# Loading and splitting the large stage-A weights during the first batch's prologue, with the raw weights staged in SBUF that later tensors reuse

A Trainium2 kernel in raw Bass, reviewed for correctness before it was run.

## The reference

~~~python
import numpy as np
import jax
import jax.numpy as jnp
def _softmax(x, axis=-1):
    return jax.nn.softmax(x, axis=axis)
def _gelu(x):
    return jax.nn.gelu(x, approximate=True)
def _silu(x):
    return jax.nn.silu(x)
def _sigmoid(x):
    return jax.nn.sigmoid(x)
def _layernorm(x, axis=-1, eps=1e-05):
    m = jnp.mean(x, axis=axis, keepdims=True)
    v = jnp.var(x, axis=axis, keepdims=True)
    return (x - m) / jnp.sqrt(v + eps)
def _scatter_add(tgt, idx, src, axis=0):
    return tgt.at[idx].add(src)
def _segment_sum(src, seg, n):
    return jax.ops.segment_sum(src, seg, n)
kernel_name = 'mk_xattn_seq_d2_seqx_r4_5b17e3'
def setup_inputs(seed: int=0):
    np.random.seed(seed)
    _w = jnp.asarray
    def _rec_inputs():
        import jax
        import jax.numpy as jnp
        _rk = jax.random.key(seed)
        x = -0.0003929 + 0.9999 * jax.random.normal(jax.random.fold_in(_rk, 1), (16, 256, 512), jnp.float32)
        _lenS = 256 - jax.random.randint(jax.random.fold_in(_rk, 7), (16,), 0, max(1, 256 // 4) + 1, jnp.int32)
        _lenS2 = 256 - jax.random.randint(jax.random.fold_in(_rk, 8), (16,), 0, max(1, 256 // 4) + 1, jnp.int32)
        _ctx_2048P = jax.random.normal(jax.random.fold_in(_rk, 11), (16, 16, 512), jnp.float32)
        _ctx_2048c = jax.random.dirichlet(jax.random.fold_in(_rk, 511), 0.3 * jnp.ones((16,), jnp.float32), (16, 256))
        _ctx_2048t = jnp.einsum('bsk,bkd->bsd', _ctx_2048c, _ctx_2048P)
        _ctx_2048t = _ctx_2048t * jax.lax.rsqrt(jnp.mean(jnp.square(_ctx_2048t)) + 1e-12) * 0.953939
        ctx_2048 = 2.81802e-05 + 1.00001 * (_ctx_2048t + 0.3 * jax.random.normal(jax.random.fold_in(_rk, 611), (16, 256, 512), jnp.float32))
        _validS = jnp.arange(256)[None, :] < _lenS[:, None]
        _validS2 = jnp.arange(256)[None, :] < _lenS2[:, None]
        _causal = jnp.tril(jnp.ones((256, 256), dtype=bool))
        mask_BxS2_ik0 = jnp.where(jnp.broadcast_to(_validS2[:, :], (16, 256)), 0, 1).astype(jnp.int32)
        return (x, ctx_2048, mask_BxS2_ik0)
    x, ctx_2048, mask_BxS2_ik0 = _rec_inputs()
    def _L0_xattn_setup():
        import jax, jax.numpy as jnp
        import numpy as np
        B, C1, C2, N = (8, 256, 256, 512)
        D = C2 // 8
        key = jax.random.key(seed)
        ks = jax.random.split(key, 8)
        s1 = 1.0 / np.sqrt(C1)
        s2 = 1.0 / np.sqrt(C2)
        return {'x1': jax.random.normal(ks[0], (B, C1, N), jnp.float32), 'x2': jax.random.normal(ks[1], (B, C2, N), jnp.float32), 'Wq': jax.random.uniform(ks[2], (D, C1), jnp.float32, -s1, s1), 'bq': jax.random.uniform(ks[3], (D,), jnp.float32, -s1, s1), 'Wk': jax.random.uniform(ks[4], (D, C2), jnp.float32, -s2, s2), 'bk': jax.random.uniform(ks[5], (D,), jnp.float32, -s2, s2), 'Wv': jax.random.uniform(ks[6], (C1, C2), jnp.float32, -s2, s2), 'bv': jax.random.uniform(ks[7], (C1,), jnp.float32, -s2, s2)}
    _L0_xattn_all = _L0_xattn_setup()
    _L0_xattn_in = {k: v for k, v in _L0_xattn_all.items() if k in ('Wq', 'bq', 'Wk', 'bk', 'Wv', 'bv')}
    del _L0_xattn_all
    def _L1_xattn_setup():
        import jax, jax.numpy as jnp
        import numpy as np
        B, P, K, H, NH = (4, 512, 64, 512, 16)
        DH = H // NH
        EPS = 1e-06
        def rmsnorm(x, w):
            var = jnp.mean(jnp.square(x), axis=-1, keepdims=True)
            return x * jax.lax.rsqrt(var + EPS) * w
        key = jax.random.key(seed)
        ks = jax.random.split(key, 12)
        s = 0.02
        return {'x': jax.random.normal(ks[0], (B, P, H), jnp.float32), 'latents': jax.random.normal(ks[1], (B, K, H), jnp.float32), 'attention_mask': jax.random.randint(ks[2], (B, P), 0, 2, jnp.int32), 'q_w': s * jax.random.normal(ks[3], (H, H), jnp.float32), 'q_b': jnp.zeros((H,), jnp.float32), 'kv_w': s * jax.random.normal(ks[4], (H, 2 * H), jnp.float32), 'kv_b': jnp.zeros((2 * H,), jnp.float32), 'out_w': s * jax.random.normal(ks[5], (H, H), jnp.float32), 'out_b': jnp.zeros((H,), jnp.float32), 'postnorm_w': jnp.ones((H,), jnp.float32), 'mlp_w1': s * jax.random.normal(ks[6], (H, 4 * H), jnp.float32), 'mlp_b1': jnp.zeros((4 * H,), jnp.float32), 'mlp_w2': s * jax.random.normal(ks[7], (4 * H, H), jnp.float32), 'mlp_b2': jnp.zeros((H,), jnp.float32)}
    _L1_xattn_all = _L1_xattn_setup()
    _L1_xattn_in = {k: v for k, v in _L1_xattn_all.items() if k in ('q_w', 'q_b', 'kv_w', 'kv_b', 'out_w', 'out_b', 'postnorm_w', 'mlp_w1', 'mlp_b1', 'mlp_w2', 'mlp_b2')}
    del _L1_xattn_all
    return {'x': x, 'ctx_2048': ctx_2048, 'mask_BxS2_ik0': mask_BxS2_ik0, 'L0_xattn_Wq': _L0_xattn_in['Wq'], 'L0_xattn_bq': _L0_xattn_in['bq'], 'L0_xattn_Wk': _L0_xattn_in['Wk'], 'L0_xattn_bk': _L0_xattn_in['bk'], 'L0_xattn_Wv': _L0_xattn_in['Wv'], 'L0_xattn_bv': _L0_xattn_in['bv'], 'L1_xattn_q_w': _L1_xattn_in['q_w'], 'L1_xattn_q_b': _L1_xattn_in['q_b'], 'L1_xattn_kv_w': _L1_xattn_in['kv_w'], 'L1_xattn_kv_b': _L1_xattn_in['kv_b'], 'L1_xattn_out_w': _L1_xattn_in['out_w'], 'L1_xattn_out_b': _L1_xattn_in['out_b'], 'L1_xattn_postnorm_w': _L1_xattn_in['postnorm_w'], 'L1_xattn_mlp_w1': _L1_xattn_in['mlp_w1'], 'L1_xattn_mlp_b1': _L1_xattn_in['mlp_b1'], 'L1_xattn_mlp_w2': _L1_xattn_in['mlp_w2'], 'L1_xattn_mlp_b2': _L1_xattn_in['mlp_b2']}
def reference(x, ctx_2048, mask_BxS2_ik0, L0_xattn_Wq, L0_xattn_bq, L0_xattn_Wk, L0_xattn_bk, L0_xattn_Wv, L0_xattn_bv, L1_xattn_q_w, L1_xattn_q_b, L1_xattn_kv_w, L1_xattn_kv_b, L1_xattn_out_w, L1_xattn_out_b, L1_xattn_postnorm_w, L1_xattn_mlp_w1, L1_xattn_mlp_b1, L1_xattn_mlp_w2, L1_xattn_mlp_b2):
    import jax
    import jax.numpy as jnp
    def _L0_xattn_ref(x1, x2, Wq, bq, Wk, bk, Wv, bv):
        import jax, jax.numpy as jnp
        import numpy as np
        B, C1, C2, N = (8, 256, 256, 512)
        D = C2 // 8
        q = jnp.einsum('bcn,dc->bnd', x1, Wq) + bq
        k = jnp.einsum('bcn,dc->bdn', x2, Wk) + bk[:, None]
        v = jnp.einsum('bcn,dc->bdn', x2, Wv) + bv[:, None]
        attn = jax.nn.softmax(jnp.einsum('bnd,bdm->bnm', q, k), axis=2)
        attn_out = jnp.einsum('bcm,bnm->bcn', v, attn)
        return attn_out + x1
    def _L1_xattn_ref(x, latents, attention_mask, q_w, q_b, kv_w, kv_b, out_w, out_b, postnorm_w, mlp_w1, mlp_b1, mlp_w2, mlp_b2):
        import jax, jax.numpy as jnp
        import numpy as np
        B, P, K, H, NH = (4, 512, 64, 512, 16)
        DH = H // NH
        EPS = 1e-06
        def rmsnorm(x, w):
            var = jnp.mean(jnp.square(x), axis=-1, keepdims=True)
            return x * jax.lax.rsqrt(var + EPS) * w
        b, p, _ = x.shape
        k_len = latents.shape[1]
        residual = latents
        h = jnp.concatenate([x, latents], axis=1)
        q = (latents @ q_w + q_b).reshape(b, k_len, NH, DH)
        kv = (h @ kv_w + kv_b).reshape(b, p + k_len, NH, DH, 2)
        kmat, v = (kv[..., 0], kv[..., 1])
        attn = jnp.einsum('bkhd,bnhd->bhkn', q, kmat) / DH
        full_mask = jnp.concatenate([attention_mask.astype(bool), jnp.ones((b, k_len), bool)], axis=-1)
        attn = jnp.where(full_mask[:, None, None, :], attn, -jnp.inf)
        attn = jax.nn.softmax(attn.astype(jnp.float32), axis=-1).astype(q.dtype)
        attn_out = jnp.einsum('bhkn,bnhd->bkhd', attn, v).reshape(b, k_len, H)
        attn_out = attn_out @ out_w + out_b + residual
        out = rmsnorm(attn_out, postnorm_w)
        out = jax.nn.gelu(out @ mlp_w1 + mlp_b1) @ mlp_w2 + mlp_b2
        return out + residual
    x = _L0_xattn_ref(x, ctx_2048, L0_xattn_Wq, L0_xattn_bq, L0_xattn_Wk, L0_xattn_bk, L0_xattn_Wv, L0_xattn_bv)
    x = _L1_xattn_ref(ctx_2048, x, mask_BxS2_ik0, L1_xattn_q_w, L1_xattn_q_b, L1_xattn_kv_w, L1_xattn_kv_b, L1_xattn_out_w, L1_xattn_out_b, L1_xattn_postnorm_w, L1_xattn_mlp_w1, L1_xattn_mlp_b1, L1_xattn_mlp_w2, L1_xattn_mlp_b2)
    return x
_drawn_inputs = setup_inputs
def setup_inputs(seed=0):
    import zlib
    import numpy as np
    out = dict(_drawn_inputs(seed))
    spreads = {'L1_xattn_q_b': (0.0, 0.8),
     'L1_xattn_kv_b': (0.0, 0.8),
     'L1_xattn_out_b': (0.0, 1.912),
     'L1_xattn_postnorm_w': (1.0, 0.2),
     'L1_xattn_mlp_b1': (0.0, 0.1),
     'L1_xattn_mlp_b2': (0.0, 0.1)}
    factors = {'L0_xattn_bk': 64.0, 'L1_xattn_q_w': 8.0, 'L1_xattn_kv_w': 8.0, 'L1_xattn_out_w': 5.733}
    for name, (base, spread) in spreads.items():
        noise = np.random.default_rng([zlib.crc32(name.encode()), seed]).standard_normal(out[name].shape)
        drawn = base * np.exp(spread * noise) if base else spread * noise
        out[name] = jnp.asarray(drawn.astype(out[name].dtype))
    for name, factor in factors.items():
        out[name] = (out[name] * factor).astype(out[name].dtype)
    return out
~~~

## The kernel before

This version passed the check below.

Parts that the change does not touch are left out, as marked.

~~~python
from contextlib import ExitStack
import numpy as np
import concourse.bass as bass
from concourse import mybir
F32 = mybir.dt.float32
F32R = mybir.dt.float32r
F16 = mybir.dt.float16
BF16 = mybir.dt.bfloat16
I32 = mybir.dt.int32
ALU = mybir.AluOpType
ACT = mybir.ActivationFunctionType
AX = mybir.AxisListType
P = 128
B, C, N = 16, 256, 512
H, D = 16, 32
HQ = 4
QUARTERS = H // HQ
HC = N // P
TB = 2 * C // P
QB = C // P
SW = 3 * D + 1
VW = 3 * D
UNITS = H * QB
MASKED = -float(2 ** 126)
F = 4 * N
FB = F // P
GROUP, RING = 2, 3
GROUPS = FB // GROUP
TILES = B * C // N
TT = N // P
EPS = 1e-6
FILL = {s: [] for s in range(UNITS)}
# ... lines 33 to 64 left out
ORDER = [name for s in range(UNITS) for name in FILL[s]]
OUT = {"aT0", "aT1", "o0", "o1", "<o0", "<o1"}
PREV = OUT | {"res"}
NEXT = {n for n in ORDER if n.strip("<") in ("mask", "split0", "split1", "Q0", "Q1", "Ks00", "Ks01") or
        n.strip("<")[0] in "zncl" or n.strip("<")[:-1] in ("KV0", "V0") or (n[:2] == "Qs" and int(n[2]) < 6)}
Z_USES = [n for n in ORDER if n[0] in "zao"]
Z_V = [n for n in Z_USES if n[1] != "S"]
Z_HI = [n for n in Z_USES if n[0] == "a" or n[:2] in ("zq", "zk", "zv", "zT")]
ON_SCALAR = {"Qs1", "Qs3", "Qs5", "Qs7", "Ks01", "Ks03", "Ks11", "Ks13", "Ks21", "Ks23", "Ks31", "Ks33"}
P_USES = [(n, "A" if n in ON_SCALAR else "V")
          for part in (True, False) for n in ORDER if n[0] in "clQK" and (n in NEXT) == part]
P_N = len(P_USES)
P_IDX = {name: i for i, (name, _) in enumerate(P_USES)}
P_DRAINER = dict(P_USES)
P_DRAINS = {e: [name for name, d in P_USES if d == e] for e in "VA"}
P_HI = ["cT0", "cT1", "lT0", "lT1"]
TMPS = [n for n, _ in P_USES if n in ("Q0", "Q1") or n[:2] == "KV"]
LAST_STEP = 10
def upto(names, name):
    return names.index(name) + 1
def after(engine, semaphore, value):
    if not isinstance(value, int) or value > 0:
        engine.wait_ge(semaphore, value)
def load_weights(nc, stage, wts, raws, consts):
    with ExitStack() as ctx:
        stages = [ctx.enter_context(nc.sbuf_tensor(f"{stage}_stage{i}", list(hi.shape), F32))
                  for i, (hi, lo, src, scale) in enumerate(wts)]
        raw_loaded = [ctx.enter_context(nc.semaphore(f"{stage}_raw_loaded{i}")) for i in range(len(wts))]
        consts_loaded = ctx.enter_context(nc.semaphore(f"{stage}_consts_loaded"))
        hi_ready = ctx.enter_context(nc.semaphore(f"{stage}_w_hi_ready"))
        lo_ready = ctx.enter_context(nc.semaphore(f"{stage}_w_lo_ready"))
        with nc.Block() as block:
            @block.sync
            def _(sp):
                for dst, src in consts:
                    sp.dma_start(dst, src).then_inc(consts_loaded, 16)
                for st, (hi, lo, src, scale), s in zip(stages, wts, raw_loaded):
                    sp.dma_start(st[:], src).then_inc(s, 16)
            @block.scalar
            def _(act):
                act.wait_ge(consts_loaded, 16 * len(consts))
                for i, (st, (hi, lo, src, scale)) in enumerate(zip(stages, wts)):
                    act.wait_ge(raw_loaded[i], 16)
                    act.activation(hi[:], st[:], ACT.Identity, scale=scale).then_inc(hi_ready, 1)
            @block.vector
            def _(dve):
                dve.wait_ge(consts_loaded, 16 * len(consts))
                for i, (st, (hi, lo, src, scale)) in enumerate(zip(stages, wts)):
                    dve.wait_ge(hi_ready, i + 1)
                    dve.scalar_tensor_tensor(out=lo[:], in0=st[:], scalar=scale, in1=hi[:].bitcast(F32),
                                             op0=ALU.mult, op1=ALU.subtract).then_inc(lo_ready, 1)
                raws(dve, consts_loaded, 16 * len(consts))
def build(nc, x, ctx_in, mask, wq3, bq3, wk3, bk3, wvT, bv, q_w, q_b, kv_w, kv_b, out_w, out_b,
          post_w, w1, b1, w2, b2, ident, out):
    lat_dram = nc.dram_tensor("lat_scratch", [B * C, N], F32, kind="Internal").ap()
    mid_dram = nc.dram_tensor("mid_scratch", [B * C, N], F32, kind="Internal").ap()
    with ExitStack() as both:
        ssq = both.enter_context(nc.sbuf_tensor("ssq", [P, B * QB], F32))
        rms = both.enter_context(nc.sbuf_tensor("rms", [P, B * QB], F32))
        idn = both.enter_context(nc.sbuf_tensor("idn", [P, P], F32))
        stage_a(nc, x, ctx_in, mask, wq3, bq3, wk3, bk3, wvT, bv, q_w, q_b, kv_w, kv_b, out_w, out_b,
                ident, lat_dram, mid_dram, ssq, idn)
        stage_b(nc, post_w, w1, b1, w2, b2, lat_dram, mid_dram, ssq, rms, idn, out)
def stage_a(nc, x, ctx_in, mask, wq3, bq3, wk3, bk3, wvT, bv, q_w, q_b, kv_w, kv_b, out_w, out_b,
            ident, lat_dram, mid_dram, ssq, idn):
    with ExitStack() as ctx:
        def sb(name, shape, dt=F32):
            return ctx.enter_context(nc.sbuf_tensor(name, shape, dt))
        def sem(name):
            return ctx.enter_context(nc.semaphore(name))
        def pair(name, shape):
            return sb(name + "_hi", shape, F32R), sb(name + "_lo", shape, F32R)
        wq_t, wk_t, wv_t = pair("wq_t", [P, QB, 3 * D]), pair("wk_t", [P, QB, 3 * D]), pair("wv_t", [P, QB, C])
        qw, kvw, ow = pair("qw", [P, HC, N]), pair("kvw", [P, HC, 2 * N]), pair("ow", [P, HC, N])
        idr = sb("idr", [P, P], F32R)
        bq = sb("bq", [3 * D, 1])
        bk = sb("bk", [3 * D, 1])
        bvc = sb("bvc", [P, QB])
        qb_row = sb("qb_row", [P, N])
        kvb_row = sb("kvb_row", [P, 2 * N])
        ob_row = sb("ob_row", [P, N])
        def chunks(w):
            return w.rearrange("(c p) m -> p c m", p=P)
        ones_col = sb("ones_col", [P, 1])
        ready = sem("setup_done")
        def raws(dve, sem_, value):
            dve.memset(ones_col[:], 1.0).then_inc(ready, 1)
            dve.wait_ge(sem_, value)
            dve.tensor_copy(idr[:], idn[:]).then_inc(ready, 1)
            dve.tensor_scalar(qb_row[:], qb_row[:], 1.0 / D, None, ALU.mult).then_inc(ready, 1)
            dve.wait_ge(ready, 3)
        load_weights(
            nc, "a",
            [(*wq_t, chunks(wq3), 1.0), (*wk_t, chunks(wk3), 1.0), (*wv_t, chunks(wvT), 1.0),
             (*qw, chunks(q_w), 1.0 / D), (*kvw, chunks(kv_w), 1.0), (*ow, chunks(out_w), 1.0)],
            raws,
            [(idn[:], ident), (bq[:], bq3), (bk[:], bk3), (bvc[:], bv),
             (qb_row[:], q_b.partition_broadcast(P)), (kvb_row[:], kv_b.partition_broadcast(P)),
             (ob_row[:], out_b.partition_broadcast(P))])
        x_raw = sb("x_raw", [P, QB, N])
        ctx_raw = sb("ctx_raw", [P, QB, N])
        mask_raw = sb("mask_raw", [P, QB], I32)
        mask_bias = sb("mask_bias", [P, TB])
        turn = pair("turn", [P, QB * N])
        x_s = [t[:, :].rearrange("p (c n) -> p c n", c=QB) for t in turn]
        vT_s = [t[:, :].rearrange("p (m c) -> p m c", m=HC) for t in turn]
        aT_s = [t[:, :].rearrange("p (c q) -> p c q", c=HC) for t in turn]
        ctx_s = pair("ctx_s", [P, QB, N])
        p0 = sb("p0", [P, 2, N])
        q_region = sb("q_region", [P, QB * H * SW], F32R)
        q_tok = q_region[:, :].rearrange("p (q h s) -> p q h s", q=QB, h=H)
        q0_stack = q_region[0:3 * D, 0:N]
        k0_stack = q_region[0:3 * D, N:2 * N]
        pT0 = [q_region[:, 2 * N + i * HC * 256:2 * N + (i + 1) * HC * 256].rearrange("p (m n) -> p m n", m=HC)
               for i in range(2)] if 2 * N + 2 * HC * 256 <= QB * H * SW else None
        lat = sb("lat", [P, QB, N])
        lat_b = sb("lat_b", [P, QB, N])
        hT = pair("hT", [P, HC, TB * P])
        q_stack = sb("q_stack", [SW, H, C], F32R)
        k_tok = sb("k_tok", [P, TB, HQ, SW], F32R)
        k_stack = sb("k_stack", [SW, 2, HQ, TB * P], F32R)
        tmp = sb("tmp", [P, 2, N])
        vs = sb("vs", [P, 2, TB, HQ, VW], BF16)
        prob = sb("prob", [P, 2, TB * P])
        pT_hi = sb("pT_hi", [P, 2, TB, P], F16)
        pT_lo = sb("pT_lo", [P, 2, TB, P], F16)
        attn = sb("attn", [P, QB, N])
        o_sum = sb("o_sum", [P, 4, D])
        nmax0, sum0, rec0 = sb("nmax0", [P, HC]), sb("sum0", [P, HC]), sb("rec0", [P, HC])
        nmax, sums, rec = sb("nmax", [P, UNITS]), sb("sums", [P, UNITS]), sb("rec", [P, 4])
        ps = [ctx.enter_context(nc.psum_tensor(f"bank{i}", [P, N], F32)) for i in range(8)]
        bank_s, bank_t, bank_p, bank_o, bank_0 = ps[0:2], ps[2:4], ps[4:6], ps[6], ps[7]
        loaded = sem("inputs_loaded")
        split_hi, split_lo = sem("split_hi"), sem("split_lo")
        z_filled, z_hi, z_drained = sem("z_filled"), sem("z_hi"), sem("z_drained_v")
        l0_max, l0_exp, l0_rec, l0_norm = sem("l0_max"), sem("l0_exp"), sem("l0_rec"), sem("l0_norm")
        lat_stored, lat_b_ready, mask_ready = sem("lat_stored"), sem("lat_b_ready"), sem("mask_ready")
        p_filled, p_hi = sem("p_filled"), sem("p_hi")
        p_drained = {"V": sem("p_drained_v"), "A": sem("p_drained_a")}
        tmp_hi, vals_hi, stacked, tmp_used, g_step = (sem("tmp_hi"), sem("vals_hi"), sem("stacked"), sem("tmp_used"),
                                                      sem("g_step"))
        s_filled, s_max, s_exp = sem("s_filled"), sem("s_max"), sem("s_exp")
        t_filled, t_hi, t_lo = sem("t_filled"), sem("t_hi"), sem("t_lo")
        av_filled, o_summed, o_ready = sem("av_filled"), sem("o_summed"), sem("o_ready")
        res_loaded = sem("res_loaded_a")
        mid_stored, squared, g_rec, zero_ready = sem("mid_stored"), sem("squared"), sem("g_rec"), sem("zero_ready")
        SPLIT3 = ((0, 0), (1, 0), (0, 1))
        def z_at(it, prev, more, uses, name):
            def n(p, m):
                return sum(u in PREV for u in uses) * p + sum(u not in PREV for u in uses) * m
            if isinstance(it, int):
                base = sum(n(i > 0, i < B - 1) for i in range(-1, it))
            else:
                base = n(0, 1) * 2 + (it - 1) * n(1, 1)
            live = [u for u in uses if (prev if u in PREV else more)]
            return base + (upto(live, name) if name else 0)
        def p_at(b, name):
            return b * P_N + P_IDX[name] + 1
        def p_dr(b, name):
            d = P_DRAINER[name]
            return p_drained[d], b * len(P_DRAINS[d]) + upto(P_DRAINS[d], name)
        def p_bank(name):
            return bank_p[P_IDX[name] % 2]
        def run(engine, step, fill, late=(), rest=None):
            def fills(names, b, prev, cur, more):
                for name in names:
                    if name in PREV and prev:
                        fill(name, b - 1, b, prev, more)
                    elif name in NEXT and more:
                        fill(name, b + 1, b, prev, more)
                    elif name not in PREV and name not in NEXT and cur:
                        fill(name, b, b, prev, more)
            def iteration(b, prev, cur, more, steps=UNITS):
                for s in range(steps):
                    step(b, s, prev, cur, more)
                    if s > 0:
                        fills([n for n in FILL[s - 1] if n in late], b, prev, cur, more)
                    if rest:
                        rest(b, s, prev, cur, more)
                    fills([n for n in FILL[s] if n not in late], b, prev, cur, more)
            fills([n for n in ORDER if n in NEXT], -1, False, False, True)
            iteration(0, False, True, True)
            with engine.Fori(1, B - 1) as b:
                iteration(b, True, True, True)
            iteration(B - 1, True, True, False)
            iteration(B, True, False, False, LAST_STEP)
        block = ctx.enter_context(nc.Block())
        @block.sync
        def _(sp):
            def load(b):
                sp.dma_start(ctx_raw[:], ctx_in[b].rearrange("(t p) n -> p t n", p=P)).then_inc(loaded, 16)
                sp.dma_start(x_raw[:], x[b].rearrange("(t p) n -> p t n", p=P)).then_inc(loaded, 16)
                sp.dma_start(mask_raw[:], mask[b]).then_inc(loaded, 16)
            def store_latents(n, it, prev):
                sp.wait_ge(z_drained, z_at(it, prev, True, Z_V, "zA1"))
                sp.dma_start(lat_dram.rearrange("(b t p) n -> b p t n", p=P, t=QB)[n], lat[:]).then_inc(lat_stored, 16)
            def residual(n):
                sp.wait_ge(lat_stored, 16 * n + 16)
                after(sp, squared, 16 * n)
                after(sp, mid_stored, 16 * n)
                sp.dma_start(lat_b[:], lat_dram.rearrange("(b t p) n -> b p t n", p=P, t=QB)[n]).then_inc(res_loaded, 16)
            def store_mid(n, it, more):
                sp.wait_ge(z_drained, z_at(it, True, more, Z_V, "o1"))
                sp.dma_start(mid_dram.rearrange("(b t p) n -> b p t n", p=P, t=QB)[n], lat_b[:]).then_inc(mid_stored, 16)
            def load_next(n):
                sp.wait_ge(p_filled, p_at(n - 1, "lT0"))
                load(n)
            load(0)
            store_latents(0, -1, False)
            load_next(1)
            store_latents(1, 0, False)
            load_next(2)
            with sp.Fori(1, B - 2) as b:
                residual(b - 1)
                store_mid(b - 1, b, True)
                store_latents(b + 1, b, True)
                load_next(b + 2)
            residual(B - 3)
            store_mid(B - 3, B - 2, True)
            store_latents(B - 1, B - 2, True)
            residual(B - 2)
            store_mid(B - 2, B - 1, False)
            residual(B - 1)
            store_mid(B - 1, B, False)
            sp.wait_ge(lat_stored, 16 * B)
            sp.wait_ge(mid_stored, 16 * B)
        @block.tensor
        def _(pe):
            def halves(name):
                return (0,) if name[0] == "<" else (1,) if "<" + name in ORDER else (0, 1)
            def z_free(n, it, prev, more, name):
                last = ([u for u in Z_USES[:Z_USES.index(name.strip("<"))] if (prev if u in PREV else more)] or [""])[-1]
                if last[1:2] == "S":
                    pe.wait_ge(l0_exp, n * HC + int(last[2]) + 1)
                else:
                    after(pe, z_drained, z_at(it, prev, more, Z_V, last))
            def l0_project(w, src):
                for i, (wp, mp) in enumerate(SPLIT3):
                    for c in range(QB):
# ... lines 304 to 350 left out
            def p_free(b, name):
# ... lines 352 to 355 left out
                else:
                    pe.wait_ge(*p_dr(b, P_USES[i - 2][0]))
            def turn(bank, src, blk):
                for hc in range(HC):
                    mm = pe.transpose(bank[:, hc * P:(hc + 1) * P], src[:, blk, hc * P:(hc + 1) * P], idn[:])
                return mm
            def project(bank, o, src, t, w, first):
                for i, (wp, mp) in enumerate(SPLIT3):
                    for hc in range(HC):
# ... lines 365 to 368 left out
            def l1_fill(b, it, prev, more, name):
# ... lines 370 to 373 left out
                if name[1] == "T":
                    if name == "lT0":
                        pe.wait_ge(z_drained, z_at(it, prev, more, Z_V, "zA1"))
                    mm = turn(bank, ctx_raw if name[0] == "c" else lat, int(name[2]))
                elif name in ("Q0", "Q1"):
# ... lines 379 to 382 left out
                elif name[:2] == "Qs":
                    i = int(name[2])
                    if i == 0:
                        pe.wait_ge(stacked, b * len(TMPS) + 2)
                    for j in range(4):
                        mm = pe.transpose(bank[0:SW, j * P:(j + 1) * P].bitcast(F32R),
# ... lines 389 to 393 left out
                else:
                    q, i = int(name[2]), int(name[3])
                    if i == 0:
                        pe.wait_ge(stacked, b * len(TMPS) + upto(TMPS, f"KV{q}1"))
                    for t in range(TB):
                        mm = pe.transpose(bank[0:SW, t * P:(t + 1) * P].bitcast(F32R), k_tok[:, t, i, :], idr[:])
# ... lines 400 to 428 left out
            def weigh(b, u):
# ... lines 430 to 433 left out
                if u % (2 * HQ) == 0:
                    pe.wait_ge(tmp_used, b * len(TMPS) + upto(TMPS, f"KV{h // HQ}1"))
                o = (u % 4) * VW
                v = vs[:, (h // HQ) % 2, :, h % HQ, :]
# ... lines 438 to 443 left out
                mm.then_inc(av_filled, 1)
            def step(b, s, prev, cur, more):
                if cur:
                    scores(b, s)
                if cur if s >= 2 else prev:
                    probs_turn(b, s - 2)
                if cur if s >= 4 else prev:
                    weigh(b, s - 4)
            def fill(name, b, it, prev, more):
                if name in OUT:
                    out(b, it, prev, more, name)
# ... lines 455 to 460 left out
        def _(act):
            def split(n, i):
                act.wait_ge(loaded, n * 48 + 48)
                hi, raw = ((x_s[0], x_raw[:]), (ctx_s[0][:], ctx_raw[:]))[i]
                act.activation(hi, raw, ACT.Copy).then_inc(split_hi, 1)
            def l0(n, it, prev, more, name):
                kind, j = name[1], int(name[2:] or 0)
# ... lines 468 to 484 left out
            def l1_fill(b, name):
                if name in P_HI:
                    t = P_HI.index(name)
                    act.wait_ge(p_filled, p_at(b, name))
                    act.activation(hT[0][:, :, t * P:(t + 1) * P],
                                   p_bank(name)[:, :].rearrange("p (c t) -> p c t", c=HC), ACT.Copy).then_inc(p_hi, 1)
                elif name in ("Q0", "Q1"):
                    qb = int(name[1])
# ... lines 493 to 497 left out
                elif name[:2] == "KV":
# ... lines 499 to 503 left out
                    act.activation(dst[:, :, 0:D], src, ACT.Copy)
                    act.activation(dst[:, :, 2 * D:3 * D], src, ACT.Copy).then_inc(tmp_hi, 1)
                elif P_DRAINER[name] == "A":
                    act.wait_ge(p_filled, p_at(b, name))
# ... lines 508 to 514 left out
            def values(b, name):
# ... lines 516 to 518 left out
                act.activation(vs[:, q % 2, 2 * half:2 * half + 2, :, 0:D].rearrange("p t h s -> p (t h) s"),
                               tmp[:, k % 2, 256:512].rearrange("p (a d) -> p a d", d=D),
                               ACT.Copy).then_inc(vals_hi, 1)
            def out(b, it, more, name):
                qb = int(name[-1])
                if name[0] == "a":
                    act.wait_ge(z_filled, z_at(it, True, more, Z_USES, name))
                    act.activation(aT_s[0][:, :, qb * P:(qb + 1) * P], bank_0[:, :].rearrange("p (c t) -> p c t", c=HC),
                                   ACT.Copy).then_inc(z_hi, 1)
                else:
                    act.wait_ge(z_drained, z_at(it, True, more, Z_V, name))
                    act.activation(p0[:, qb, :], lat_b[:, qb, :], ACT.Square,
                                   accum_out=ssq[:, bass.ds(b * QB + qb, 1)]).then_inc(squared, 8)
# ... lines 532 to 536 left out
            def prob_round(b, u):
                act.wait_ge(t_filled, b * UNITS + u + 1)
                after(act, av_filled, b * UNITS + u - 1)
                act.activation(pT_hi[:, u % 2, :, :], bank_t[u % 2][:, :].rearrange("p (t q) -> p t q", t=TB),
                               ACT.Copy).then_inc(t_hi, 1)
            def step(b, s, prev, cur, more):
                if cur if s >= 3 else prev:
                    prob_round(b, s - 3)
                if cur:
                    soft(b, s)
            def fill(name, b, it, prev, more):
                if name[:5] == "split":
                    split(b, int(name[5]))
                elif name in OUT and name in Z_USES:
                    out(b, it, more, name)
                elif name in Z_USES:
                    l0(b, it, prev, more, name)
                elif name[0] == "V":
                    values(b, name)
                elif name in P_IDX:
                    l1_fill(b, name)
            run(act, step, fill, TMPS + ["o0", "o1"])
        @block.vector
        def _(dve):
            def mask_to_bias(n):
                dve.wait_ge(loaded, n * 48 + 48)
                after(dve, stacked, n * len(TMPS))
                dve.tensor_scalar(mask_bias[:, 0:QB], mask_raw[:, :], 0.0, MASKED, ALU.is_equal,
                                  ALU.mult).then_inc(mask_ready, 1)
            def stack_rest(stack, rows, bias):
                return dve.scalar_tensor_tensor(out=stack[rows, :], in0=bank_0[rows, :], scalar=bias[rows, 0:1],
                                                in1=stack[rows, :].bitcast(F32), op0=ALU.add, op1=ALU.subtract)
            def l0(n, it, prev, more, name):
                kind, j = name[1], int(name[2:] or 0)
                if kind == "S":
                    dve.wait_ge(z_filled, z_at(it, prev, more, Z_USES, name))
                    dve.tensor_reduce(nmax0[:, j:j + 1], bank_0[:, :], AX.X, ALU.max, negate=True).then_inc(l0_max, 1)
# ... lines 574 to 600 left out
            def l1_fill(b, name):
                if name in P_HI:
                    t = P_HI.index(name)
                    part = slice(t * P, (t + 1) * P)
                    dve.wait_ge(p_hi, b * len(P_HI) + t + 1)
                    dve.tensor_tensor(hT[1][:, :, part], p_bank(name)[:, :].rearrange("p (c t) -> p c t", c=HC),
                                      hT[0][:, :, part].bitcast(F32), ALU.subtract).then_inc(p_drained["V"], 1)
                elif name in TMPS:
                    k = TMPS.index(name)
# ... lines 610 to 629 left out
            def out(b, it, more, name):
                qb = int(name[-1])
                if name[0] == "a":
                    dve.wait_ge(z_hi, z_at(it, True, more, Z_HI, name))
                    part = slice(qb * P, (qb + 1) * P)
                    dve.tensor_tensor(aT_s[1][:, :, part], bank_0[:, :].rearrange("p (c t) -> p c t", c=HC),
                                      aT_s[0][:, :, part].bitcast(F32), ALU.subtract).then_inc(z_drained, 1)
                else:
                    dve.wait_ge(z_filled, z_at(it, True, more, Z_USES, name))
# ... lines 639 to 643 left out
            def prob_rest(b, u):
                dve.wait_ge(t_hi, b * UNITS + u + 1)
                dve.tensor_tensor(pT_lo[:, u % 2, :, :], bank_t[u % 2][:, :].rearrange("p (t q) -> p t q", t=TB),
                                  pT_hi[:, u % 2, :, :], ALU.subtract).then_inc(t_lo, 1)
            def heads_out(b, g, prev, more):
                n = UNITS // 4
# ... lines 650 to 659 left out
                for hh in range(2):
                    ins = dve.tensor_tensor(
                        attn[:, :, (2 * i + hh) * D:(2 * i + hh + 1) * D], o_sum[:, 2 * hh:2 * hh + 2, :],
                        rec[:, 2 * hh:2 * hh + 2].rearrange("p (q o) -> p q o", o=1).to_broadcast([P, 2, D]),
                        ALU.mult)
                ins.then_inc(o_ready, 1)
            def step(b, s, prev, cur, more):
                if cur:
                    peak(b, s)
            def rest(b, s, prev, cur, more):
                if cur if s >= 3 else prev:
                    prob_rest(b, s - 3)
                if s % 4 == 3 and (cur if s >= 7 else prev):
                    heads_out(b, s // 4 - 1, prev, more)
            def fill(name, b, it, prev, more):
                if name == "mask":
                    mask_to_bias(b)
                elif name[0] == "n":
                    reciprocal(b, int(name[1]))
                elif name in OUT and name in Z_USES:
                    out(b, it, more, name)
                elif name in Z_USES:
                    l0(b, it, prev, more, name)
                elif name in P_IDX:
                    l1_fill(b, name)
            run(dve, step, fill, Z_V + P_HI, rest)
        @block.gpsimd
        def _(pool):
            def stack_rest(b, name):
                k = TMPS.index(name)
                pool.wait_ge(tmp_hi, b * len(TMPS) + k + 1)
                if name[0] == "Q":
                    dst = q_tok[:, k, :, :]
                    src = tmp[:, k % 2, :].rearrange("p (h d) -> p h d", d=D)
                    pool.tensor_tensor(dst[:, :, 2 * D:3 * D], src, dst[:, :, 0:D].bitcast(F32),
                                       ALU.subtract).then_inc(tmp_used, 1)
                    pool.tensor_copy(dst[:, :, 3 * D:SW], ones_col[:, :].rearrange("p (a o) -> p a o", o=1)
                                     .to_broadcast([P, H, 1])).then_inc(stacked, 1)
                    return
                half = int(name[3])
                if name == "KV00":
                    pool.wait_ge(mask_ready, b + 1)
                src = tmp[:, k % 2, 0:256].rearrange("p (a d) -> p a d", d=D)
                dst = k_tok[:, 2 * half:2 * half + 2, :, :].rearrange("p t h s -> p (t h) s")
                pool.tensor_tensor(dst[:, :, D:2 * D], src, dst[:, :, 0:D].bitcast(F32), ALU.subtract)
                for t in range(2 * half, 2 * half + 2):
                    ins = pool.tensor_copy(k_tok[:, t, :, 3 * D:SW], mask_bias[:, t:t + 1].rearrange(
                        "p (a o) -> p a o", o=1).to_broadcast([P, HQ, 1]))
                ins.then_inc(stacked, 1)
            def values_rest(b, name):
# ... lines 710 to 713 left out
                pool.wait_ge(vals_hi, b * 2 * QUARTERS + k - 1)
                pool.tensor_tensor(v[:, :, D:2 * D], val, v[:, :, 0:D], ALU.subtract).then_inc(g_step, 1)
                pool.wait_ge(g_step, n + 1)
                pool.tensor_tensor(val, val, v[:, :, 0:D], ALU.subtract).then_inc(g_step, 1)
                pool.wait_ge(g_step, n + 2)
                pool.tensor_tensor(v[:, :, 2 * D:3 * D], val, v[:, :, D:2 * D], ALU.subtract).then_inc(tmp_used, 1)
            def split(b, i):
                hi, lo, raw = ((x_s[0], x_s[1], x_raw[:]), (ctx_s[0][:], ctx_s[1][:], ctx_raw[:]))[i]
                pool.wait_ge(split_hi, b * 2 + i + 1)
                pool.tensor_tensor(lo, raw, hi.bitcast(F32), ALU.subtract).then_inc(split_lo, 1)
            def normalise(b, nb):
                pool.wait_ge(l0_rec, b * HC + nb + 1)
                pool.tensor_tensor(p0[:, nb % 2, :], p0[:, nb % 2, :], rec0[:, nb:nb + 1].to_broadcast([P, N]),
                                   ALU.mult).then_inc(l0_norm, 1)
            def residual(b):
                pool.wait_ge(res_loaded, b * 16 + 16)
                for qb in range(QB):
                    ins = pool.tensor_tensor(lat_b[:, qb, :], lat_b[:, qb, :], ob_row[:, :], ALU.add)
                ins.then_inc(lat_b_ready, 1)
            pool.memset(mask_bias[:, QB:TB], 0.0).then_inc(zero_ready, 1)
            pool.wait_ge(zero_ready, 1)
            def step(b, s, prev, cur, more):
                pass
            def fill(name, b, it, prev, more):
                if name == "res":
                    residual(b)
# ... lines 740 to 748 left out
def stage_b(nc, post_w, w1, b1, w2, b2, lat_dram, mid_dram, ssq, rms, idn, out):
    with ExitStack() as ctx:
        def sb(name, shape, dt=F32):
            return ctx.enter_context(nc.sbuf_tensor(name, shape, dt))
        def sem(name):
            return ctx.enter_context(nc.semaphore(name))
# ... lines 755 to 770 left out
        ps = [ctx.enter_context(nc.psum_tensor(f"b_bank{i}", [P, N], F32)) for i in range(8)]
# ... lines 772 to 782 left out
        def _(sp):
# ... lines 784 to 791 left out
            def weights(i):
                if i >= RING:
                    sp.wait_ge(w_lo, i - RING + 1)
                group = slice(i * GROUP, i * GROUP + GROUP)
                sp.dma_start(w1_raw[:, i % RING], w1_in[:, :, i * GROUP * P:(i + 1) * GROUP * P]
                             ).then_inc(raw_loaded[i % RING], 16)
                sp.dma_start(w2_raw[:, i % RING], w2_in[:, group, :]).then_inc(raw_loaded[i % RING], 16)
            for dst, src in ((pw[:], post_w), (b1c[:], b1), (b2_row[:], b2.partition_broadcast(P))):
                sp.dma_start(dst, src).then_inc(consts_loaded, 16)
            sp.dma_start(mid[:], tokens(mid_dram, 0)).then_inc(mid_loaded, 16)
            for i in range(GROUPS):
# ... lines 803 to 809 left out
        def _(pe):
            def turn(t, first=False):
                pe.wait_ge(normed, t * TT + TT)
                for j in range(TT):
# ... lines 814 to 818 left out
            def up(t, f):
# ... lines 820 to 823 left out
                if isinstance(t, int) and t == 0 and f % GROUP == 0:
                    pe.wait_ge(w_lo, f // GROUP + 1)
                for i, (wp, mp) in enumerate(SPLIT3):
                    for hc in range(HC):
# ... lines 828 to 856 left out
        def _(act):
            act.wait_ge(mean, 1)
            act.activation(rms[:], ssq[:], ACT.Sqrt).then_inc(root, 1)
            def turn_round(t):
                for j in range(TT):
                    act.wait_ge(turned, t * TT + j + 1)
                    act.activation(hT[0][:, :, j * P:(j + 1) * P], bank_d[j][:, :].rearrange("p (c t) -> p c t", c=HC),
                                   ACT.Copy).then_inc(turn_hi, 1)
            def tile(t, more):
                for f in range(FB):
# ... lines 867 to 874 left out
            def weights(i):
                act.wait_ge(raw_loaded[i % RING], 32 * (i // RING + 1))
                for c in range(HC):
                    act.activation(w1_s[0][:, c, i * GROUP * P:(i + 1) * GROUP * P], w1_raw[:, i % RING, c, :],
                                   ACT.Identity, scale=pw[:, c:c + 1])
                act.activation(w2_s[0][:, i * GROUP:(i + 1) * GROUP, :], w2_raw[:, i % RING], ACT.Copy).then_inc(w_hi, 1)
            act.wait_ge(consts_loaded, 48)
            weights(0)
            turn_round(0)
# ... lines 884 to 889 left out
        def _(dve):
            dve.tensor_scalar(ssq[:], ssq[:], 1.0 / N, EPS, ALU.mult, ALU.add).then_inc(mean, 1)
            dve.wait_ge(root, 1)
            dve.reciprocal(rms[:], rms[:]).then_inc(inverse, 1)
            dve.wait_ge(inverse, 1)
            def norm(t):
                dve.wait_ge(mid_loaded, t * 16 + 16)
                for j in range(TT):
                    dve.tensor_scalar(mid[:, j, :], mid[:, j, :], rms[:, bass.ds(t * TT + j, 1)], None,
                                      ALU.mult).then_inc(normed, 1)
            def turn_rest(t):
                for j in range(TT):
                    dve.wait_ge(turn_hi, t * TT + j + 1)
                    dve.tensor_tensor(hT[1][:, :, j * P:(j + 1) * P], bank_d[j][:, :].rearrange("p (c t) -> p c t", c=HC),
                                      hT[0][:, :, j * P:(j + 1) * P].bitcast(F32), ALU.subtract).then_inc(turn_lo, 1)
            def split(t, f):
                dve.wait_ge(gelu_done, t * FB + f + 1)
# ... lines 907 to 912 left out
                dve.tensor_tensor(g_s[1][:, f % 2, :], g[:, f % 2, :], g_s[0][:, f % 2, :].bitcast(F32),
                                  ALU.subtract).then_inc(g_ready, 1)
            def tile(t, more):
                for f in range(FB):
# ... lines 917 to 927 left out
            def weights(i):
                dve.wait_ge(w_hi, i + 1)
                for c in range(HC):
                    part = slice(i * GROUP * P, (i + 1) * GROUP * P)
# ... lines 932 to 935 left out
                dve.tensor_tensor(w2_s[1][:, part, :], w2_raw[:, i % RING], w2_s[0][:, part, :].bitcast(F32),
                                  ALU.subtract).then_inc(w_lo, 1)
            norm(0)
            dve.wait_ge(consts_loaded, 48)
            weights(0)
            turn_rest(0)
# ... lines 942 to 953 left out
def kernel(x, ctx_2048, mask_BxS2_ik0, L0_xattn_Wq, L0_xattn_bq, L0_xattn_Wk, L0_xattn_bk, L0_xattn_Wv,
# ... lines 955 to 959 left out
    def stacked(a):
        return np.tile(np.asarray(a).T, (1, 3))
# ... lines 962 to 967 left out
    arrays = dict(
        x=x, ctx_in=ctx_2048, mask=np.asarray(mask_BxS2_ik0).reshape(B, QB, P).transpose(0, 2, 1),
        wq3=stacked(L0_xattn_Wq), bq3=np.tile(np.asarray(L0_xattn_bq), 3).reshape(3 * D, 1),
        wk3=stacked(L0_xattn_Wk), bk3=np.tile(np.asarray(L0_xattn_bk), 3).reshape(3 * D, 1),
# ... lines 972 to 978 left out
    args = [nc.dram_tensor(k, v.shape, mybir.dt.from_np(v.dtype), kind="ExternalInput").ap() for k, v in arrays.items()]
    result = nc.dram_tensor("result", (B * C, N), F32, kind="ExternalOutput").ap()
# ... lines 981 to 984 left out
~~~

## The change

The kernel used to load and split all stage-A weights before any attention work began. This version waits only for the three small layer-0 weights and the constants. It queues the first batch's inputs and the raw `q_w`, `kv_w` and `out_w` behind them, and splits each large weight into hi and lo parts at chosen points of the first batch's layer-0 prologue. The raw weights live in a temporary `w_raw` that is released at once, so that `hT` and the tensors after it can take its space, and the main phase needs no more SBUF than before.

~~~diff
--- before.py
+++ after.py
@@ -78,43 +78,43 @@
 P_DRAINER = dict(P_USES)
 P_DRAINS = {e: [name for name, d in P_USES if d == e] for e in "VA"}
 P_HI = ["cT0", "cT1", "lT0", "lT1"]
 TMPS = [n for n, _ in P_USES if n in ("Q0", "Q1") or n[:2] == "KV"]
+WEIGHTS_BEFORE = ["zS2", "zT2", "cT0"]
 LAST_STEP = 10
 def upto(names, name):
     return names.index(name) + 1
 def after(engine, semaphore, value):
     if not isinstance(value, int) or value > 0:
         engine.wait_ge(semaphore, value)
-def load_weights(nc, stage, wts, raws, consts):
+def load_small(nc, wts, consts, rest, early):
     with ExitStack() as ctx:
-        stages = [ctx.enter_context(nc.sbuf_tensor(f"{stage}_stage{i}", list(hi.shape), F32))
-                  for i, (hi, lo, src, scale) in enumerate(wts)]
-        raw_loaded = [ctx.enter_context(nc.semaphore(f"{stage}_raw_loaded{i}")) for i in range(len(wts))]
-        consts_loaded = ctx.enter_context(nc.semaphore(f"{stage}_consts_loaded"))
-        hi_ready = ctx.enter_context(nc.semaphore(f"{stage}_w_hi_ready"))
-        lo_ready = ctx.enter_context(nc.semaphore(f"{stage}_w_lo_ready"))
+        stages = [ctx.enter_context(nc.sbuf_tensor(f"stage{i}", list(hi.shape), F32))
+                  for i, (hi, lo, src) in enumerate(wts)]
+        raw_loaded = [ctx.enter_context(nc.semaphore(f"raw_loaded{i}")) for i in range(len(wts))]
+        consts_loaded = ctx.enter_context(nc.semaphore("consts_loaded_a"))
+        hi_ready = ctx.enter_context(nc.semaphore("w_hi_ready"))
+        lo_ready = ctx.enter_context(nc.semaphore("w_lo_ready"))
         with nc.Block() as block:
             @block.sync
             def _(sp):
+                for st, (hi, lo, src), s in zip(stages, wts, raw_loaded):
+                    sp.dma_start(st[:], src).then_inc(s, 16)
                 for dst, src in consts:
                     sp.dma_start(dst, src).then_inc(consts_loaded, 16)
-                for st, (hi, lo, src, scale), s in zip(stages, wts, raw_loaded):
-                    sp.dma_start(st[:], src).then_inc(s, 16)
+                early(sp)
             @block.scalar
             def _(act):
-                act.wait_ge(consts_loaded, 16 * len(consts))
-                for i, (st, (hi, lo, src, scale)) in enumerate(zip(stages, wts)):
+                for i, (st, (hi, lo, src)) in enumerate(zip(stages, wts)):
                     act.wait_ge(raw_loaded[i], 16)
-                    act.activation(hi[:], st[:], ACT.Identity, scale=scale).then_inc(hi_ready, 1)
+                    act.activation(hi[:], st[:], ACT.Copy).then_inc(hi_ready, 1)
             @block.vector
             def _(dve):
-                dve.wait_ge(consts_loaded, 16 * len(consts))
-                for i, (st, (hi, lo, src, scale)) in enumerate(zip(stages, wts)):
+                for i, (st, (hi, lo, src)) in enumerate(zip(stages, wts)):
                     dve.wait_ge(hi_ready, i + 1)
-                    dve.scalar_tensor_tensor(out=lo[:], in0=st[:], scalar=scale, in1=hi[:].bitcast(F32),
-                                             op0=ALU.mult, op1=ALU.subtract).then_inc(lo_ready, 1)
-                raws(dve, consts_loaded, 16 * len(consts))
+                    dve.tensor_tensor(lo[:], st[:], hi[:].bitcast(F32), ALU.subtract).then_inc(lo_ready, 1)
+                rest(dve, consts_loaded, 16 * len(consts))
+                dve.wait_ge(lo_ready, len(wts))
 def build(nc, x, ctx_in, mask, wq3, bq3, wk3, bk3, wvT, bv, q_w, q_b, kv_w, kv_b, out_w, out_b,
           post_w, w1, b1, w2, b2, ident, out):
     lat_dram = nc.dram_tensor("lat_scratch", [B * C, N], F32, kind="Internal").ap()
     mid_dram = nc.dram_tensor("mid_scratch", [B * C, N], F32, kind="Internal").ap()
@@ -146,26 +146,36 @@
         def chunks(w):
             return w.rearrange("(c p) m -> p c m", p=P)
         ones_col = sb("ones_col", [P, 1])
         ready = sem("setup_done")
-        def raws(dve, sem_, value):
+        def rest(dve, sem_, value):
             dve.memset(ones_col[:], 1.0).then_inc(ready, 1)
             dve.wait_ge(sem_, value)
             dve.tensor_copy(idr[:], idn[:]).then_inc(ready, 1)
             dve.tensor_scalar(qb_row[:], qb_row[:], 1.0 / D, None, ALU.mult).then_inc(ready, 1)
             dve.wait_ge(ready, 3)
-        load_weights(
-            nc, "a",
-            [(*wq_t, chunks(wq3), 1.0), (*wk_t, chunks(wk3), 1.0), (*wv_t, chunks(wvT), 1.0),
-             (*qw, chunks(q_w), 1.0 / D), (*kvw, chunks(kv_w), 1.0), (*ow, chunks(out_w), 1.0)],
-            raws,
-            [(idn[:], ident), (bq[:], bq3), (bk[:], bk3), (bvc[:], bv),
-             (qb_row[:], q_b.partition_broadcast(P)), (kvb_row[:], kv_b.partition_broadcast(P)),
-             (ob_row[:], out_b.partition_broadcast(P))])
         x_raw = sb("x_raw", [P, QB, N])
         ctx_raw = sb("ctx_raw", [P, QB, N])
         mask_raw = sb("mask_raw", [P, QB], I32)
         mask_bias = sb("mask_bias", [P, TB])
+        loaded, w_loaded = sem("inputs_loaded"), [sem(f"w_loaded{i}") for i in range(3)]
+        w_hi, w_lo = sem("w_hi_a"), sem("w_lo_a")
+        def load(sp, b):
+            sp.dma_start(ctx_raw[:], ctx_in[b].rearrange("(t p) n -> p t n", p=P)).then_inc(loaded, 16)
+            sp.dma_start(x_raw[:], x[b].rearrange("(t p) n -> p t n", p=P)).then_inc(loaded, 16)
+            sp.dma_start(mask_raw[:], mask[b]).then_inc(loaded, 16)
+        with nc.sbuf_tensor("w_raw", [P, HC, 4 * N], F32) as w_raw:
+            big = [(w_raw[:, :, 0:N], qw, q_w, 1.0 / D), (w_raw[:, :, N:3 * N], kvw, kv_w, 1.0),
+                   (w_raw[:, :, 3 * N:4 * N], ow, out_w, 1.0)]
+            def early(sp):
+                load(sp, 0)
+                for (raw, parts, src, scale), s in zip(big, w_loaded):
+                    sp.dma_start(raw, chunks(src)).then_inc(s, 16)
+            load_small(nc, [(*wq_t, chunks(wq3)), (*wk_t, chunks(wk3)), (*wv_t, chunks(wvT))],
+                       [(idn[:], ident), (bq[:], bq3), (bk[:], bk3), (bvc[:], bv),
+                        (qb_row[:], q_b.partition_broadcast(P)), (kvb_row[:], kv_b.partition_broadcast(P)),
+                        (ob_row[:], out_b.partition_broadcast(P))], rest, early)
+        hT = pair("hT", [P, HC, TB * P])
         turn = pair("turn", [P, QB * N])
         x_s = [t[:, :].rearrange("p (c n) -> p c n", c=QB) for t in turn]
         vT_s = [t[:, :].rearrange("p (m c) -> p m c", m=HC) for t in turn]
         aT_s = [t[:, :].rearrange("p (c q) -> p c q", c=HC) for t in turn]
@@ -178,9 +188,8 @@
         pT0 = [q_region[:, 2 * N + i * HC * 256:2 * N + (i + 1) * HC * 256].rearrange("p (m n) -> p m n", m=HC)
                for i in range(2)] if 2 * N + 2 * HC * 256 <= QB * H * SW else None
         lat = sb("lat", [P, QB, N])
         lat_b = sb("lat_b", [P, QB, N])
-        hT = pair("hT", [P, HC, TB * P])
         q_stack = sb("q_stack", [SW, H, C], F32R)
         k_tok = sb("k_tok", [P, TB, HQ, SW], F32R)
         k_stack = sb("k_stack", [SW, 2, HQ, TB * P], F32R)
         tmp = sb("tmp", [P, 2, N])
@@ -193,9 +202,8 @@
         nmax0, sum0, rec0 = sb("nmax0", [P, HC]), sb("sum0", [P, HC]), sb("rec0", [P, HC])
         nmax, sums, rec = sb("nmax", [P, UNITS]), sb("sums", [P, UNITS]), sb("rec", [P, 4])
         ps = [ctx.enter_context(nc.psum_tensor(f"bank{i}", [P, N], F32)) for i in range(8)]
         bank_s, bank_t, bank_p, bank_o, bank_0 = ps[0:2], ps[2:4], ps[4:6], ps[6], ps[7]
-        loaded = sem("inputs_loaded")
         split_hi, split_lo = sem("split_hi"), sem("split_lo")
         z_filled, z_hi, z_drained = sem("z_filled"), sem("z_hi"), sem("z_drained_v")
         l0_max, l0_exp, l0_rec, l0_norm = sem("l0_max"), sem("l0_exp"), sem("l0_rec"), sem("l0_norm")
         lat_stored, lat_b_ready, mask_ready = sem("lat_stored"), sem("lat_b_ready"), sem("mask_ready")
@@ -224,9 +232,9 @@
             d = P_DRAINER[name]
             return p_drained[d], b * len(P_DRAINS[d]) + upto(P_DRAINS[d], name)
         def p_bank(name):
             return bank_p[P_IDX[name] % 2]
-        def run(engine, step, fill, late=(), rest=None):
+        def run(engine, step, fill, late=(), rest=None, split_weights=None):
             def fills(names, b, prev, cur, more):
                 for name in names:
                     if name in PREV and prev:
                         fill(name, b - 1, b, prev, more)
@@ -241,21 +249,21 @@
                         fills([n for n in FILL[s - 1] if n in late], b, prev, cur, more)
                     if rest:
                         rest(b, s, prev, cur, more)
                     fills([n for n in FILL[s] if n not in late], b, prev, cur, more)
-            fills([n for n in ORDER if n in NEXT], -1, False, False, True)
+            for name in ORDER:
+                if name in WEIGHTS_BEFORE and split_weights:
+                    split_weights(WEIGHTS_BEFORE.index(name))
+                if name in NEXT:
+                    fills([name], -1, False, False, True)
             iteration(0, False, True, True)
             with engine.Fori(1, B - 1) as b:
                 iteration(b, True, True, True)
             iteration(B - 1, True, True, False)
             iteration(B, True, False, False, LAST_STEP)
         block = ctx.enter_context(nc.Block())
         @block.sync
         def _(sp):
-            def load(b):
-                sp.dma_start(ctx_raw[:], ctx_in[b].rearrange("(t p) n -> p t n", p=P)).then_inc(loaded, 16)
-                sp.dma_start(x_raw[:], x[b].rearrange("(t p) n -> p t n", p=P)).then_inc(loaded, 16)
-                sp.dma_start(mask_raw[:], mask[b]).then_inc(loaded, 16)
             def store_latents(n, it, prev):
                 sp.wait_ge(z_drained, z_at(it, prev, True, Z_V, "zA1"))
                 sp.dma_start(lat_dram.rearrange("(b t p) n -> b p t n", p=P, t=QB)[n], lat[:]).then_inc(lat_stored, 16)
             def residual(n):
@@ -267,10 +275,9 @@
                 sp.wait_ge(z_drained, z_at(it, True, more, Z_V, "o1"))
                 sp.dma_start(mid_dram.rearrange("(b t p) n -> b p t n", p=P, t=QB)[n], lat_b[:]).then_inc(mid_stored, 16)
             def load_next(n):
                 sp.wait_ge(p_filled, p_at(n - 1, "lT0"))
-                load(n)
-            load(0)
+                load(sp, n)
             store_latents(0, -1, False)
             load_next(1)
             store_latents(1, 0, False)
             load_next(2)
@@ -554,9 +561,15 @@
                 elif name[0] == "V":
                     values(b, name)
                 elif name in P_IDX:
                     l1_fill(b, name)
-            run(act, step, fill, TMPS + ["o0", "o1"])
+            def split_weights(i):
+                raw, parts, src, scale = big[i]
+                act.wait_ge(w_loaded[i], 16)
+                act.activation(parts[0][:], raw, ACT.Copy, scale=scale).then_inc(w_hi, 1)
+                if i == len(big) - 1:
+                    act.wait_ge(w_lo, len(big))
+            run(act, step, fill, TMPS + ["o0", "o1"], None, split_weights)
         @block.vector
         def _(dve):
             def mask_to_bias(n):
                 dve.wait_ge(loaded, n * 48 + 48)
@@ -681,9 +694,14 @@
                 elif name in Z_USES:
                     l0(b, it, prev, more, name)
                 elif name in P_IDX:
                     l1_fill(b, name)
-            run(dve, step, fill, Z_V + P_HI, rest)
+            def split_weights(i):
+                raw, parts, src, scale = big[i]
+                dve.wait_ge(w_hi, i + 1)
+                dve.scalar_tensor_tensor(out=parts[1][:], in0=raw, scalar=scale, in1=parts[0][:].bitcast(F32),
+                                         op0=ALU.mult, op1=ALU.subtract).then_inc(w_lo, 1)
+            run(dve, step, fill, Z_V + P_HI, rest, split_weights)
         @block.gpsimd
         def _(pool):
             def stack_rest(b, name):
                 k = TMPS.index(name)
~~~

## The check

The check is the build for the chip, then a run in the instruction-level simulator with its race detector on. The run must end, and the outputs must be finite and agree with the reference within bounds. The ways it can end:

A. it passes
B. a data race: two accesses to the same memory (SBUF, PSUM or DRAM) that nothing orders, a PSUM bank conflict among them
C. a semaphore race: a wait that different increments can meet, or an increment or clear that is not ordered with a wait and can change what the wait sees
D. deadlock or hang: instructions wait on each other for ever, whether the build finds the cycle, the simulator stops, or the run times out
E. NaN or inf turns up in an output or on the way
F. wrong values: finite, but they differ from the reference by more than the check allows
G. a read of memory that was never written or still holds another tile's data, or an access out of bounds
H. the build refuses the kernel: no space, an operand or instruction that the hardware rules do not allow, or a check of the builder such as low-precision accumulation
I. the chip stops the program with an error

## The review, before the run

**Least trusted: the lifetime of `w_raw`.** `with nc.sbuf_tensor("w_raw", [P, HC, 4 * N], F32)` closes right after `load_small`. The DMAs into it are only issued there, and nothing in that block waits on `w_loaded`. ScalarE and VectorE read `w_raw` much later, in `split_weights`. Whatever is allocated next shares these bytes with the incoming DMAs and the pending reads.

Sizes per partition:
- `w_raw` is 4 × 2048 × 4 B = 32 KiB.
- `hT` has two parts of 4 × 512 × 4 B, 16 KiB together.
- `turn` has two parts of 4 KiB.
- `ctx_s` has two parts of 4 KiB.

In allocation order, `hT` covers bytes 0–16K of the old `w_raw`, `turn` 16–24K and `ctx_s` 24–32K. The space must be reused. Stage A's tensors already total about 206 KiB of the roughly 208 KiB that the Trainium skill's SBUF page calls usable, so another 32 KiB cannot sit beside them.

Each weight is a column slice such as `w_raw[:, :, 0:N]`, so every one touches all four 8 KiB chunks. Chunk 2 lies under `turn` and chunk 3 under `ctx_s`.

**Who writes there first.**
- `hT` is guarded. ScalarE's third `split_weights`, placed before `cT0`, ends in `act.wait_ge(w_lo, len(big))`. VectorE writes `hT[1]` only after `p_hi`, which ScalarE raises after that wait.
- `turn` and `ctx_s` are not guarded. `x_s` is a view of `turn`. The prologue runs `split0` and `split1` before any score step, because the projections need them. The first weight split comes only at `zS2`.
- ScalarE's `split` waits only for `loaded`, `n * 48 + 48`, which is 48 for batch 0. It then writes `x_s[0]` and `ctx_s[0]`. GpSimd writes the lo halves after `split_hi`.
- The weight DMAs are queued after the three input DMAs and signal `w_loaded`, which neither engine has waited on by then.

So `act.activation(hi, raw, ACT.Copy)` into `turn_hi` (16–20K) and the DMAs of `q_w` (16–18K) and `kv_w` (18–22K) write the same bytes with nothing ordering them. The 4 MiB of weights will very likely still be landing. Without a detector, either the DMA overwrites the split inputs or the split overwrites raw weights, and the values would be wrong but finite. With the race detector, the unordered writes should be reported first.

**Checked and found sound:**
- Small weights: ScalarE waits `raw_loaded[i]`, VectorE waits `hi_ready`, then `dve.wait_ge(lo_ready, len(wts))`. The small stages sit above `w_raw` and are finished when freed.
- Constants: seven DMAs give 112, which VectorE waits for in `rest`. Other engines rely on the end of the block.
- `loaded`: batch 0 is now issued in `early` and removed from the main sync block, so it still counts 48 per batch.
- `w_loaded[i]` reaches 16 once, and `w_hi` and `w_lo` reach 3. Both engines walk the same `ORDER`. ScalarE's final wait follows its third `w_hi` increment, so there is no cycle, assuming `zS2`, `zT2`, `cT0` stand in that order in the hidden `FILL`.
- PE reads of `qw`, `kvw` and `ow` are ordered through `w_lo`, then `p_hi`, then `p_drained`.
- Prologue: the rewritten loop over `ORDER` calls the same NEXT fills in the same order. Engines that pass no `split_weights` are unchanged.
- Shapes and numerics: `[P, 4, M]` slices match the weight tensors. The 1/32 scale is a power of two and is applied in both halves.
- PSUM use is unchanged.
- Semaphore names were made distinct. A clash with hidden stage-B names is a small risk.

Chances: A 4%, B 82%, C 1%, D 2%, E 1%, F 5%, G 3%, H 2%, I 0%.

Forecast: B

## The result

The version read memory that it had not written, or went out of bounds.

~~~text
RuntimeError: Attempt to read data for sbuf tensor turn_hi (id: 39) accessed memory that's potentially conflicting with
  - w_raw (line 166, 
~~~

## The repair

A later version passed the same check. Against the failing version:

~~~diff
--- before.py
+++ after.py
@@ -169,33 +169,33 @@
             def early(sp):
                 load(sp, 0)
                 for (raw, parts, src, scale), s in zip(big, w_loaded):
                     sp.dma_start(raw, chunks(src)).then_inc(s, 16)
             load_small(nc, [(*wq_t, chunks(wq3)), (*wk_t, chunks(wk3)), (*wv_t, chunks(wvT))],
                        [(idn[:], ident), (bq[:], bq3), (bk[:], bk3), (bvc[:], bv),
                         (qb_row[:], q_b.partition_broadcast(P)), (kvb_row[:], kv_b.partition_broadcast(P)),
                         (ob_row[:], out_b.partition_broadcast(P))], rest, early)
         hT = pair("hT", [P, HC, TB * P])
+        q_stack = sb("q_stack", [SW, H, C], F32R)
         turn = pair("turn", [P, QB * N])
         x_s = [t[:, :].rearrange("p (c n) -> p c n", c=QB) for t in turn]
         vT_s = [t[:, :].rearrange("p (m c) -> p m c", m=HC) for t in turn]
         aT_s = [t[:, :].rearrange("p (c q) -> p c q", c=HC) for t in turn]
         ctx_s = pair("ctx_s", [P, QB, N])
         p0 = sb("p0", [P, 2, N])
         q_region = sb("q_region", [P, QB * H * SW], F32R)
         q_tok = q_region[:, :].rearrange("p (q h s) -> p q h s", q=QB, h=H)
         q0_stack = q_region[0:3 * D, 0:N]
         k0_stack = q_region[0:3 * D, N:2 * N]
         pT0 = [q_region[:, 2 * N + i * HC * 256:2 * N + (i + 1) * HC * 256].rearrange("p (m n) -> p m n", m=HC)
                for i in range(2)] if 2 * N + 2 * HC * 256 <= QB * H * SW else None
         lat = sb("lat", [P, QB, N])
         lat_b = sb("lat_b", [P, QB, N])
-        q_stack = sb("q_stack", [SW, H, C], F32R)
         k_tok = sb("k_tok", [P, TB, HQ, SW], F32R)
         k_stack = sb("k_stack", [SW, 2, HQ, TB * P], F32R)
         tmp = sb("tmp", [P, 2, N])
         vs = sb("vs", [P, 2, TB, HQ, VW], BF16)
         prob = sb("prob", [P, 2, TB * P])
         pT_hi = sb("pT_hi", [P, 2, TB, P], F16)
         pT_lo = sb("pT_lo", [P, 2, TB, P], F16)
         attn = sb("attn", [P, QB, N])
         o_sum = sb("o_sum", [P, 4, D])
~~~

## Which parts matter

Each of these was run through the same check:

- only the part of the repair at lines 178 to 178 (from `turn = pair("turn", [P, QB * N])`) of the failing version: was refused by the build ("ValueError: Tensor name 'q_stack' already used (TensorDebugInfo(tensor_name='q_stack', format='NHC', shape=VecI64([97, 16, 256]))) /   line 1000, in kernel: build(nc, *args, result) /   line 125, in build: stage_a(nc, x, ctx_in, mask, wq3, bq3, wk3, bk3, wvT, bv, q_w, q_b, kv_w, kv_b, out_w, out_b,")

## Why

**The fault.** `with nc.sbuf_tensor("w_raw", [P, HC, 4 * N], F32) as w_raw:` is line 166, the line the message points at. The block closes as soon as `load_small` returns. By then `early` has only queued the three weight DMAs. They signal `w_loaded`, and no engine waits on it before `split_weights` in the main block. The allocator is therefore handed back bytes that DMAs may have yet to fill and that ScalarE and VectorE have yet to read.

**The arithmetic, per partition.**
- `w_raw` takes 4 × 2048 × 4 B = 32 KiB.
- Next comes `hT`, two parts of 8 KiB, over 0–16K.
- `turn_hi` follows at 16–20K, `turn_lo` at 20–24K, and the two parts of `ctx_s` at 24–32K.
- Row chunk 2 of `w_raw` covers 16–24K: `q_w` at 16–18K, `kv_w` at 18–22K, `out_w` at 22–24K.

So the first half of `x_s[0]` lies on `q_w` bytes and its second half on `kv_w` bytes.

**The order of events.** For batch 0, ScalarE's `split` waits only for `loaded` to reach 48. It then writes `x_s[0]`, which is `turn_hi`. The weight DMAs were queued behind those inputs and write the same bytes with no ordering between them.

The hi half is read next, by GpSimd in `pool.tensor_tensor(lo, raw, hi.bitcast(F32), ALU.subtract)` and by the layer-0 matmuls. The simulator refused a read through `turn_hi` because the bytes were potentially in conflict with `w_raw`.

Making `split` wait for `w_loaded` would not be enough. The raw weights are consumed only from `zS2` on, after the layer-0 projections have needed `x_s`. The split would then overwrite raw weights that had not yet been read.

**The repair.** It moves one declaration. `q_stack`, `[SW, H, C]` in 4-byte elements, takes 16 × 256 × 4 B = 16 KiB. With `hT` it fills exactly the 32 KiB that `w_raw` held. `turn` and `ctx_s` now start above that range.

This cures the fault rather than silencing the check, because the early-written buffers no longer share storage with the weights. The two tensors that do share it are written late:
- `hT[0]` is written by ScalarE after `act.wait_ge(w_lo, len(big))`. `hT[1]` is written by VectorE after `p_hi`, which ScalarE raises only after that wait.
- `q_stack` is filled from the `Qs` transposes. PE starts those after `pe.wait_ge(stacked, b * len(TMPS) + 2)`, that is, after `Q0` and `Q1`. These depend on `hT` and on the split `qw`.

The lines that drain `Qs` and the lists in `FILL` are left out above, so for `q_stack` the passing run carries part of the proof.

`turn` now lies where the small stages of `load_small` were. That is harmless, since both engines finish with those inside its block.

**What the partial run shows.** Inserting the new `q_stack` line alone was refused by the build because the name was already used. The insertion and the deletion are two halves of one move, so this run says nothing about which half cures the fault. No other line of the repair changes anything.

**Not settled.** The message printed is cut short and names no engine. It does not say which read of `turn_hi` tripped the check, nor whether the weight DMA had landed by then or was still in flight.

## On a chip

It would very likely do harm on a chip, as wrong values: depending on timing, the weight DMAs overwrite the split `x` and `ctx`, or those splits overwrite raw weights not yet read. This rests on the code and on the Trainium skill's page "DMA: Bandwidth & Descriptors", by which a DMA's data is known to have landed only at the full completion count; no chip run is shown.

## The review in hindsight

The review named the cause and chose another letter. It put `w_raw` first, laid out `hT`, `turn` and `ctx_s` over its 32 KiB, and showed that `split` waits only for `loaded` while the weight DMAs signal `w_loaded`. That is the fault, down to `turn_hi` over `q_w` and `kv_w`.

The step that went wrong is "With the race detector, the unordered writes should be reported first." It assumed without checking that the detector speaks before the simulator's check on who owns the bytes being read.

The two writers here go through different tensors, one of them already freed, and the simulator refuses a read of bytes that still belong to an earlier tensor. A reader follows at once: GpSimd's `hi.bitcast(F32)` operand, right after `split_hi`. Following the trace one step further, from the write of `turn_hi` to its first read, would have made G a strong rival to B instead of 3%.

## What to carry to other kernels

When a load is made asynchronous, its staging bytes must stay untouched by others until the last read of them, not just until the call that issues the DMA returns. If the buffer is released early so that later tensors can use the space, add up the sizes in allocation order. Check for every tensor on those bytes that waits order its first write after the last staged read; fill the range with tensors written late, as moving `q_stack` did here. When two differently named tensors share live bytes, the simulator may refuse the read before the race detector reports the writes.
